# A change to a kernel

A Trainium2 kernel in raw Bass. Each change is traced through the code before it is run; then its result is given, and at the end why.

## The inputs

From the reference program:

~~~python
kernel_name = 'mk_gps_d2_gnn_r8_9f1b54'
~~~

The reference program's inputs, by name, type and shape:

~~~text
x: float32 [6250, 256]
src: int32 [206250]
dst: int32 [206250]
edge_type_16: int32 [206250]
L0_gnn_W: float32 [256, 256]
L0_gnn_attn_l: float32 [1, 8, 32]
L0_gnn_attn_r: float32 [1, 8, 32]
L0_gnn_bias: float32 [256]
L0_mix_Wqkv: float32 [256, 768]
L0_mix_Wproj: float32 [256, 256]
L0_mix_bproj: float32 [256]
L0_mix_ln_g: float32 [256]
L0_mix_ln_b: float32 [256]
L0_mix_Wg1: float32 [256, 64]
L0_mix_bg1: float32 [64]
L0_mix_Wg2: float32 [64, 256]
L0_mix_bg2: float32 [256]
L0_ffn_gamma: float32 [256]
L0_ffn_beta: float32 [256]
L0_ffn_Wr: float32 [256, 8]
L0_ffn_br: float32 [8]
L0_ffn_W1: float32 [8, 256, 512]
L0_ffn_b1: float32 [8, 512]
L0_ffn_W2: float32 [8, 512, 256]
L0_ffn_b2: float32 [8, 256]
L1_gnn_basis: float32 [8, 256, 256]
L1_gnn_comp: float32 [16, 8]
L1_gnn_root: float32 [256, 256]
L1_gnn_bias: float32 [256]
L1_mix_Wq: float32 [256, 256]
L1_mix_Wkv: float32 [512, 256]
L1_mix_Wproj: float32 [256, 256]
L1_mix_bproj: float32 [256]
L1_ffn_router_w: float32 [8, 256]
L1_ffn_w1: float32 [8, 256, 256]
L1_ffn_b1: float32 [8, 256]
L1_ffn_w2: float32 [8, 256, 256]
L1_ffn_b2: float32 [8, 256]
~~~

## The kernel

This version passes the check below. Parts that the changes do not touch are left out, as marked.

~~~python
from contextlib import ExitStack, contextmanager
import concourse.bass as bass
from concourse import mybir
P = 128
G = 8
R = 7
LAG = 4
GE = G * P
C = 256
KC = C // P
HEADS = 8
D = C // HEADS
REL = 16
NE = 8
U = 4
# ... lines 16 to 28 left out
AX = mybir.AxisListType
# ... lines 30 to 32 left out
ds = bass.ds
# ... lines 34 to 74 left out
def normalise_stats(nc, name, src, mean, rstd, eps, NB, twice=False, width=C, rstd_twice=None, six=None):
# ... lines 76 to 79 left out
    with ExitStack() as c:
# ... lines 81 to 84 left out
        spread = c.enter_context(nc.sbuf_tensor(name + "_spread", [P, n, NB], F32))
# ... lines 86 to 89 left out
        with nc.Block() as block:
            @block.vector
            def _(v):
# ... lines 93 to 96 left out
                v.tensor_tensor(tmp[:, 1, :], six[:, :, 1], six[:, :, 4], ALU.subtract)
# ... lines 98 to 117 left out
def opening(nc, z, S, k, mean, rstd, rstd2, ratio, wqc):
# ... lines 119 to 125 left out
    with ExitStack() as c:
        sem = c.enter_context(semaphores(nc, "op_"))
        sb = lambda n, s, d=F32: c.enter_context(nc.sbuf_tensor("op_" + n, s, d))
# ... lines 129 to 180 left out
        with nc.Block() as block:
# ... lines 182 to 233 left out
            def _(p):
# ... lines 235 to 239 left out
                p.iota(limit[:], [[0, 1]], base=0, channel_multiplier=P,
# ... lines 241 to 245 left out
                p.iota(iotas[:], [[1, P]], base=0, channel_multiplier=0)
                p.iota(k.pair_group[:], [[1, nch * P]], base=0, channel_multiplier=0)
                p.iota(gid[:], [[P, nch]], base=0, channel_multiplier=1,
                       allow_small_or_imprecise_dtypes=True)
                p.iota(blockno[:], [[1, NB - 1]], base=1, channel_multiplier=0,
                       allow_small_or_imprecise_dtypes=True)
                p.iota(place_i[:], [[0, 1]], base=0, channel_multiplier=1)
                p.iota(k.place[:], [[0, 1]], base=0, channel_multiplier=1,
                       allow_small_or_imprecise_dtypes=True).then_inc(made, 1)
                p.wait_ge(ready, 1)
                for q, (lo, hi) in enumerate(spans):
                    p.wait_ge(scaled, q + 1)
                    for b in range(lo, hi):
                        if b >= 4:
                            p.wait_ge(turned, b - 3)
                        p.tensor_scalar(st[:, b % 4, 0:C], xv[:, b, 0:C], mean[:, b:b + 1], rstd2[:, b:b + 1],
                                        ALU.subtract, ALU.mult).then_inc(staged, 1)
# ... lines 263 to 319 left out
            def _(v):
# ... lines 321 to 329 left out
                v.tensor_reduce(counts[:], below[:], AX.X, ALU.add)
                v.drain()
                v.tensor_copy(counti[:], counts[:]).then_inc(cvt, 1)
                def stats(q):
# ... lines 334 to 339 left out
                    v.tensor_tensor(tmp[:, 1, lo:hi], six[:, lo:hi, 1], six[:, lo:hi, 4], ALU.subtract)
# ... lines 341 to 369 left out
                v.tensor_copy(k.iota[:], iotas[:])
# ... lines 371 to 377 left out
                for b in range(NB):
# ... lines 379 to 397 left out
                    if b == tables_at:
# ... lines 399 to 407 left out
                        v.tensor_reduce(tables[:], hit[:], AX.X, ALU.add)
# ... lines 409 to 412 left out
                    if b == rows_at:
                        v.wait_ge(held, 16)
                        v.tensor_tensor(hold[:], hold[:], parts[:].to_broadcast([P, z.CHUNKS * GE]), ALU.bitwise_and)
# ... lines 416 to 418 left out
                        v.tensor_scalar(k.pair_node[:], blocks[:], float(P), None, ALU.mult)
                        v.tensor_tensor(k.pair_group[:], k.pair_group[:], k.pair_block[:], ALU.subtract)
# ... lines 421 to 440 left out
        with nc.Block() as block:
            @block.gpsimd
            def _(p):
                for b in range(NB):
# ... lines 445 to 448 left out
                    p.tensor_scalar(st[:, b % 4, 0:C], xv[:, b, 0:C], mean[:, b:b + 1], rstd[:, b:b + 1],
                                    ALU.subtract, ALU.mult).then_inc(normed, 1)
# ... lines 451 to 497 left out
            def _(v):
                v.wait_ge(top_turned, 1)
                for kc in range(KC):
                    v.tensor_reduce(top[:, kc:kc + 1], psT[:, 0, kc * P:(kc + 1) * P], AX.X, ALU.max)
# ... lines 502 to 505 left out
                v.tensor_reduce(lows[:], k.a12[:].rearrange("p (b a) -> p b a", a=A2)[:, :, 0:HEADS], AX.X, ALU.min)
                v.drain()
                v.tensor_reduce(low[:, 0:1], lows[:], AX.X, ALU.min).then_inc(lowed, 1)
                v.wait_ge(low_turned, 1)
                v.tensor_reduce(lowest[:, 0:1], psT[0:1, 1, 0:P], AX.X, ALU.min)
                v.tensor_reduce(lowest[:, 1:2], psT[0:1, 1, 0:P], AX.X, ALU.min).then_inc(low_known, 1)
                v.memset(cbd[:], 0.0)
                v.wait_ge(known, 1)
                for b in range(NB):
                    if b >= 4:
                        v.wait_ge(summed, b - 3)
                    v.tensor_tensor(ek[:, b % 4, :], kn[:, b * C:(b + 1) * C], psK[:, 0, 0:C], ALU.subtract
                                    ).then_inc(less, 1)
                    if b % 3 == 2:
                        v.tensor_scalar(st[:, b % 4, 0:C], xv[:, b, 0:C], mean[:, b:b + 1], rstd[:, b:b + 1],
                                        ALU.subtract, ALU.mult).then_inc(normed_too, 1)
# ... lines 522 to 527 left out
                    if b == 8:
                        v.wait_ge(held, 80)
                        v.tensor_copy(k.dstf[:], ints)
# ... lines 531 to 583 left out
        sb = lambda n, s, d=F32: c.enter_context(nc.sbuf_tensor("mo_" + n, s, d))
# ... lines 585 to 799 left out
def attention(nc, z, k, S):
    NB = z.NB
    with ExitStack() as c:
        sem = c.enter_context(semaphores(nc, "ga_"))
        sb = lambda n, s, d=F32: c.enter_context(nc.sbuf_tensor("ga_" + n, s, d))
# ... lines 805 to 812 left out
        with nc.Block() as block:
# ... lines 814 to 820 left out
            def _(v):
# ... lines 822 to 824 left out
                for q, (lo, hi) in enumerate(parts):
                    n = hi - lo
                    v.drain()
                    v.tensor_tensor(mean[:, 0:n, :].rearrange("p b (h d) -> p b h d", d=D), heads[:, lo:hi, :, 0:D],
                                    rden[:, lo:hi, :].unsqueeze(3).to_broadcast([P, n, HEADS, D]), ALU.mult)
# ... lines 830 to 832 left out
def numbers(nc, k, sem, psN):
    with nc.Block() as block:
        @block.tensor
        def _(pe):
            pe.matmul(psN[:, 0:P], k.ones[0:1, :], k.iota[0:1, :], start=True, stop=True)
def spread_nodes(pe, k, psB, g, half):
    return pe.matmul(psB[:, half * 512:(half + 1) * 512], k.pick[:, ds(g % 64, 1)].to_broadcast([P, P]),
                     k.node_rows[:, ds(g // 64 * GE + half * 512, 512)], start=True, stop=True)
def attend(nc, z, k, S):
# ... lines 842 to 845 left out
    with ExitStack() as c:
        sem = c.enter_context(semaphores(nc, "ga_"))
        sb = lambda n, s, d=F32: c.enter_context(nc.sbuf_tensor("ga_" + n, s, d))
        ring = sb("ring", [P, R * G, HROW])
        flags = sb("flags", [GH, 2 * G * P], BF16)
        hot = sb("hot", [P, U, G, P])
# ... lines 852 to 866 left out
        psN = c.enter_context(nc.psum_tensor("ga_psN", [P, 512], F32))
# ... lines 868 to 882 left out
        iota = psN[:, 0:P].unsqueeze(1).to_broadcast([P, G, P])
        with nc.Block() as block:
            @block.vector
            def _(v):
# ... lines 887 to 893 left out
                v.tensor_tensor(left, rows[:, :, HEADS:], parts[:, :, :, 2], ALU.subtract)
                v.drain()
                v.tensor_tensor(parts[:, :, :, 1], rows[:, :, 0:HEADS], parts[:, :, :, 0], ALU.subtract)
                v.tensor_copy(parts[:, :, :, 3], left)
                v.drain()
                v.tensor_tensor(parts[:, :, :, 4], left, parts[:, :, :, 3], ALU.subtract)
                v.tensor_scalar(here[:], k.pair_node[:], k.place[:, 0:1], -1.0, ALU.add, ALU.mult)
        numbers(nc, k, sem, psN)
        with nc.Block() as block:
# ... lines 903 to 907 left out
            def _(act):
                act.sem_inc(weights, BASE - 2)
                act.sem_inc(spent, BASE - 3)
                def step(t, u, group):
# ... lines 912 to 917 left out
                    act.wait_ge(ready, group + 1)
# ... lines 919 to 921 left out
                    act.activation(sta[:], ring[:, ds(slot(group), G), HC1:HROW], ACT.Identity, bias=k.least[:, 1:2]
# ... lines 923 to 937 left out
            def _(pe):
# ... lines 939 to 941 left out
                def sum_up(t, u, part):
                    for j in part:
                        o = pe.matmul(psS[:, u % 2, 0:MROW], hot[:, u, j, :], msg[:, u % 2, j, :],
                                      start=j == 0, stop=j == G - 1)
                    return o
                def step(t, u, group, block_no):
# ... lines 948 to 953 left out
                    if n3:
                        pe.wait_ge(spent, now)
                        spread_nodes(pe, k, psB, group(3), 0)
                        spread_nodes(pe, k, psB, group(3), 1).then_inc(spread, 1)
# ... lines 958 to 962 left out
                    if n3:
                        pe.wait_ge(marked, now)
                        for j in range(G):
                            ones = hot[:, (u + 3) % U, j, :].bitcast(BF16).rearrange("p (n h) -> p n h", h=2)[:, :, 1]
# ... lines 967 to 988 left out
            def _(v):
# ... lines 990 to 994 left out
                def fade(t, u, b):
                    heads = k.xb[:, ds(b * XW, HC1)].rearrange("p (h w) -> p h w", w=HW)
                    v.tensor_tensor(heads, heads, w[:, u % 2, G, :].unsqueeze(2).to_broadcast([P, HEADS, HW]),
# ... lines 998 to 1001 left out
                def step(t, u, group, block_no):
# ... lines 1003 to 1014 left out
                    if n3:
                        lasts = k.last[:, ds(group(3) * G, G)].unsqueeze(2).to_broadcast([P, G, HEADS])
                        v.tensor_tensor(ends[:], psQ_v, lasts, ALU.mult)
                        v.tensor_tensor(peaks[:, 0, :, :], psQ_v, lasts, ALU.mult)
                    if n1:
                        v.tensor_reduce(theirs[:], psL_v[:, :, :, 2:], AX.X, ALU.add)
                        v.tensor_reduce(both[:, s1, 1, 0:G, :], psL_v, AX.X, ALU.add)
                        v.tensor_tensor(mine[:, 0:HEADS], halves[:, :, 0], halves[:, :, 1], ALU.add)
                    if n2:
                        v.tensor_reduce(red[:], psX_v.rearrange("p j h -> p h j"), AX.X, ALU.max)
                    v.drain()
                    if n1:
                        v.tensor_tensor(both[:, s1, 0, 0:G, :], ring[:, ds(slot(group(1)), G), HC1:HROW], theirs[:],
                                        ALU.add)
                        v.tensor_tensor(both[:, s1, 1, G, :], mine[:, 0:HEADS], mine[:, HEADS:], ALU.add)
                    if n3:
                        v.tensor_tensor(peaks[:, 1, :, :], ends[:], peaks[:, 0, :, :], ALU.subtract)
# ... lines 1032 to 1043 left out
                    if n2:
                        v.tensor_tensor(pieces[:, :, 1], own[:], pieces[:, :, 0], ALU.subtract).then_inc(shifts, 1)
                    if n1:
                        v.tensor_tensor(arg[:, s1, :, :], bent[:, 0, :, :], bent[:, 1, :, :], ALU.subtract).then_inc(args, 1)
                    if n0:
                        v.wait_ge(summed, now)
                    if n3:
                        v.scalar_tensor_tensor(
                            hot[:, (u + 3) % U, :, :], iota, k.pair_node[:, ds(t + 3, 1)],
                            k.dstf[:, ds(group(3) * G, G)].unsqueeze(2).to_broadcast([P, G, P]), ALU.add, ALU.is_equal
                        ).then_inc(marked, 1)
                    v.tensor_tensor_scan(scan[:], flags[:, ds((group(4) % (2 * G)) * P, P)], psI[0:GH, 0:P], -BIG,
# ... lines 1056 to 1058 left out
                    if n1:
                        g = group(1)
                        v.tensor_tensor(msg[:, s1, :, HC1:], psN[:, 0:REL].unsqueeze(1).to_broadcast([P, G, REL]),
                                        k.etf[:, ds(g * G, G)].unsqueeze(2).to_broadcast([P, G, REL]), ALU.is_equal)
                        v.wait_ge(weights, now)
                        v.scalar_tensor_tensor(
                            msg[:, s1, :, 0:HC1].rearrange("p j (h w) -> p j h w", w=HW),
                            w[:, s1, 0:G, :].unsqueeze(3).to_broadcast([P, G, HEADS, HW]), MOST,
# ... lines 1067 to 1086 left out
def relation_rows(nc, z, k, S, late):
# ... lines 1088 to 1090 left out
    with ExitStack() as c:
        sem = c.enter_context(semaphores(nc, "rr_"))
        sb = lambda n, s, d=F32: c.enter_context(nc.sbuf_tensor("rr_" + n, s, d))
# ... lines 1094 to 1125 left out
        with nc.Block() as block:
# ... lines 1127 to 1143 left out
            def _(p):
                start_at(p, BASE, staged)
                p.wait_ge(ready, 1)
                for b in range(NB):
                    p.wait_ge(summed, done(b - 4))
                    p.tensor_scalar(st[:, b % 4, 0:C], k.xb[:, b * XW:b * XW + C], k.mean[:, b:b + 1],
                                    k.rstd[:, b:b + 1], ALU.subtract, ALU.mult).then_inc(staged, 1)
# ... lines 1151 to 1257 left out
        with nc.Block() as block:
# ... lines 1259 to 1284 left out
                for m in range(KC):
                    for kc in range(KC):
                        pe.transpose(psC[:, m, kc * P:(kc + 1) * P], cs[:, kc, m * P:(m + 1) * P], k.ident[:])
                for kc in range(KC):
                    t = pe.matmul(psT[:, 0, kc * P:(kc + 1) * P], kcol[:, kc, :], k.ident[:], start=True, stop=True)
                t.then_inc(worked, 1)
                body(1, 1, 0)
                pe.wait_ge(step, 2)
                for m in range(KC):
                    for kc in range(KC):
                        t = pe.matmul(psD[:, m, 0:C], wv[:, kc, m * P:(m + 1) * P], ct[:, kc, :],
                                      start=kc == 0, stop=kc == KC - 1)
                t.then_inc(worked, 1)
                body(2, 0, 1)
                pe.wait_ge(step, 3)
                for m in range(KC):
                    for kc in range(KC):
                        t = pe.matmul(psC[:, m, 0:C], cbd[:, kc, m * P:(m + 1) * P], wp[:, kc, :],
                                      start=kc == 0, stop=kc == KC - 1)
                t.then_inc(worked, 1)
                body(3, 1, 1)
                with pe.Fori(2, NB // 2) as i:
                    body(i * 2, 0, i)
                    body(i * 2 + 1, 1, i)
                for b in range(NB // 2 * 2, NB):
                    body(b, b % 2, b // 2)
            @block.vector
            def _(v):
                v.tensor_copy(cs[:], psC[:, :, 0:C + 2])
                v.drain()
                for kc in range(KC):
                    o = v.tensor_scalar(kcol[:, kc, :], k.ones[:], cs[:, kc, C:C + 1], None, ALU.mult)
                o.then_inc(step, 1)
                v.wait_ge(worked, 1)
                v.tensor_copy(ct[:], psC[:, :, 0:C])
                v.tensor_copy(late.ksum[:], psT[:, 0, 0:C]).then_inc(step, 1)
                v.wait_ge(worked, 2)
                for kc in range(KC):
                    for q in range(P // D):
                        a = kc * P + q * D
                        o = v.tensor_copy(cbd[q * D:(q + 1) * D, kc, a:a + D],
                                          psD[q * D:(q + 1) * D, kc, a:a + D])
                o.then_inc(step, 1)
                v.wait_ge(worked, 3)
                v.tensor_copy(late.ctxw[:], psC[:, :, 0:C])
                rows = k.xb[:].rearrange("p (b f) -> p b f", f=XW)
                v.tensor_tensor(bias[:, 0, :], bias[:, 0, :], bias[:, 1, :], ALU.add)
                v.tensor_scalar(share[:], rows[:, :, HC1:], 1.0, None, ALU.max)
                v.scalar_tensor_tensor(k.src_at[:], k.src_at[:], float(REL), k.etf[:], ALU.mult, ALU.add)
                v.drain()
                v.tensor_tensor(rows[:, :, 0:C], rows[:, :, 0:C], bias[:, 0, :].unsqueeze(1).to_broadcast([P, NB, C]),
                                ALU.add)
                v.reciprocal(share[:], share[:])
                for q in range(3):
                    v.drain()
                    v.tensor_copy(late.share[:, :, q, :], share[:])
                    if q < 2:
                        v.drain()
                        v.tensor_tensor(share[:], share[:], late.share[:, :, q, :], ALU.subtract)
            @block.sync
            def _(sp):
                rows = k.y_dram.rearrange("(n r) c -> n (r c)", r=REL)
                def place(b, u):
                    sp.wait_ge(freed, done(b - 2))
                    sp.dma_start(xt[:, u, :], k.x_dram[ds(b * P, P), :]).then_inc(placed[u], 16)
                def body(b, u, i, last):
                    if not last:
                        place(b + 1, 1 - u)
                    for half in range(2):
                        width = REL * C // 2
                        sp.wait_ge(parts_in, b * YP + YP // 2 * (half + 1) + 2)
                        sp.dma_start(rows[ds(b * P, P), half * width:(half + 1) * width], y[:, half, :]
                                     ).then_inc(stored[half], 16)
                place(0, 0)
                two_at_a_time(sp, NB, body)
                for half in range(2):
                    sp.wait_ge(stored[half], 16 * NB)
def relations(nc, z, k, S, late):
    NB = z.NB
    with ExitStack() as c:
# ... lines 1365 to 1371 stand in the diff
        picked = sb("picked", [P, G, 3, REL])
        xt = sb("xt", [P, C])
        xq = sb("xq", [P, C])
        qf = sb("qf", [P, C])
        low = sb("low", [P, C])
        den = sb("den", [P, HEADS])
        psN = c.enter_context(nc.psum_tensor("rg_psN", [P, 512], F32))
        psE = c.enter_context(nc.psum_tensor("rg_psE", [P, 512], F32))
        psB = c.enter_context(nc.psum_tensor("rg_psB", [P, GE], F32))
        psL = c.enter_context(nc.psum_tensor("rg_psL", [P, 2, 512], F32))
        psS = c.enter_context(nc.psum_tensor("rg_psS", [P, 2, 512], F32))
        gathered = [sem(f"gathered{s}") for s in range(R)]
        ready, room, go, spread, spent, looked, weighted, summed = (
            sem(x) for x in ("ready", "room", "go", "spread", "spent", "looked", "weighted", "summed"))
        placed, queried, floored, powered, scaled, turned, back, out, added = (sem("q_" + x) for x in (
# ... lines 1387 to 1394 stand in the diff
        assert last + 1 < full
        with nc.Block() as block:
            report_groups(nc, z, block, k, gathered, ready, room, summed, BASE)
            gather_groups(nc, z, block, k, k.y_dram, k.src_at, ring, gathered, room, go)
            @block.scalar
            def _(act):
                def body(i):
                    act.wait_ge(out, i)
                    act.dma_start(xt[:], k.x_dram[ds((i - 1) * P, P), :]).then_inc(placed, 16)
                    act.wait_ge(floored, i)
                    act.nop()
                    act.activation(low[:], low[:], ACT.Exp).then_inc(powered, 1)
                    act.wait_ge(turned, i)
                    act.nop()
                    act.copy(xq[:], psE[:, 0:C]).then_inc(back, 1)
                act.sem_inc(out, 1)
                with act.Fori(1, last) as i:
                    body(i)
            @block.tensor
            def _(pe):
                pe.sem_inc(looked, BASE - 2)
                pe.sem_inc(summed, BASE)
                pe.sem_inc(spread, BASE - 4)
                def query(i):
                    pe.wait_ge(placed, i * 16)
                    pe.wait_ge(added, i)
                    for kc in range(KC):
                        t = pe.matmul(psE[:, 0:C], xt[:, kc * P:(kc + 1) * P], late.wq[:, kc, :],
                                      start=kc == 0, stop=kc == KC - 1)
                    t.then_inc(queried, 1)
                def turn(i):
                    pe.wait_ge(scaled, i)
                    pe.sem_inc(go, 1)
                    for kc in range(KC):
                        t = pe.transpose(psE[:, kc * P:(kc + 1) * P], qf[:, kc * P:(kc + 1) * P], k.ident[:])
                    t.then_inc(turned, 1)
                def finish(i):
                    pe.wait_ge(back, i)
                    for kc in range(KC):
                        pe.matmul(psE[:, C:2 * C], xt[:, kc * P:(kc + 1) * P], late.root[:, kc, :],
                                  start=kc == 0, stop=False)
                    for kc in range(KC):
                        t = pe.matmul(psE[:, C:2 * C], xq[:, kc * P:(kc + 1) * P], late.ctxw[:, kc, :],
                                      start=False, stop=kc == KC - 1)
                    t.then_inc(out, 1)
                def step(t, u, group, block_no, mine, i=None):
                    early = isinstance(t, int)
                    now = t + BASE if early else pe.snap(t + BASE)
                    if i is not None and u == 3:
                        turn(i)
                    if not early or t >= 0:
                        pe.wait_ge(weighted, now)
                        pe.wait_ge(ready, mine + 1)
                        rows = ring[:, ds((mine % R) * G, G), :]
                        for j in range(G):
                            o = pe.matmul(psS[:, u % 2, 0:C], hot_w[:, u % 2, j, :], rows[:, j, :],
                                          start=j == 0, stop=j == G - 1)
                        o.then_inc(summed, 1)
                    if i is not None and u == 0:
                        query(i)
                    if not early or t + 2 >= 0:
                        for j in range(G):
                            o = pe.matmul(psL_v[:, u % 2, j, :, :], hot_t[:, u % 2, j * P:(j + 1) * P],
                                          share[:, ds(block_no(2) * 3 * REL, 3 * REL)], start=True, stop=True)
                        o.then_inc(looked, 1)
                    if i is not None and u == 3:
                        finish(i)
                    if not early or now > 0:
                        pe.wait_ge(spent, now)
                    spread_nodes(pe, k, psB, group(4), 0)
                    spread_nodes(pe, k, psB, group(4), 1).then_inc(spread, 1)
                for t in range(-4, U):
                    step(t, t % U, lambda d: one_of(pe, k.pair_group, t + d, z.NGT - 1),
                         lambda d: one_of(pe, k.pair_block, t + d, z.NB - 1),
                         one_of(pe, k.pair_group, t, z.NGT - 1) if t >= 0 else None)
                for lo, hi, more in ((1, last, True), (last, full, False)):
                    with pe.Fori(lo, hi) as i, ExitStack() as held:
                        groups = Ahead(pe, held, f"per_g{lo}_", k.pair_group, 4, U, z.NGT - 1)
                        blocks = Ahead(pe, held, f"per_b{lo}_", k.pair_block, 2, U, z.NB - 1)
                        groups.load(i * U)
                        blocks.load(i * U)
                        for u in range(U):
                            step(i * U + u, u, lambda d: groups.at(u + d), lambda d: blocks.at(u + d),
                                 one_of(pe, k.pair_group, i * U + u, z.NGT - 1), i if more else None)
            @block.vector
            def _(v):
                v.sem_inc(weighted, BASE - 1)
                v.sem_inc(spent, BASE - 4)
                v.sem_inc(added, 1)
                def add_up(t, u, b):
                    rows = k.xb[:, ds(b * XW, C)]
                    v.tensor_tensor(rows, rows, psS[:, u % 2, 0:C], ALU.add)
                def floor(i):
                    v.wait_ge(queried, i)
                    v.tensor_scalar(low[:], psE[:, 0:C], 0.0, None, ALU.min).then_inc(floored, 1)
                def query(i):
                    v.wait_ge(powered, i)
                    v.scalar_tensor_tensor(qf[:], psE[:, 0:C], 0.0, low[:], ALU.max, ALU.add)
                def measure(i):
                    v.tensor_tensor(low[:], qf[:], late.ksum[:], ALU.mult)
                def gather(i):
                    v.tensor_reduce(den[:], low[:].rearrange("p (h d) -> p h d", d=D), AX.X, ALU.add)
                def bound(i):
                    v.tensor_scalar(den[:], den[:], 1e-6, None, ALU.max)
                    v.drain()
                    v.reciprocal(den[:], den[:])
                def scale(i):
                    q = qf[:].rearrange("p (h d) -> p h d", d=D)
                    v.tensor_tensor(q, q, den[:].unsqueeze(2).to_broadcast([P, HEADS, D]), ALU.mult
                                    ).then_inc(scaled, 1)
                def add(i):
                    rows = k.xb[:, ds((i - 2) * XW, C)]
                    v.drain()
                    v.wait_ge(out, i)
                    v.tensor_tensor(rows, rows, psE[:, C:2 * C], ALU.add).then_inc(added, 1)
                def step(t, u, group, block_no, i=None, more=False, late_add=False):
                    early = isinstance(t, int)
                    now = t + BASE if early else v.snap(t + BASE)
                    n1, n2, n3 = (not early or t + q >= 0 for q in (1, 2, 3))
                    if n1:
                        v.wait_ge(looked, now)
                        if more and u == 1:
# ... lines 1517 to 1532 stand in the diff
                                        ALU.is_equal)
                    if more and u == 1:
                        measure(i)
                    if more and u == 2:
                        bound(i)
                    if not early or t >= 1:
                        v.wait_ge(summed, now)
                        add_up(t - 1, u + 1, block_no(-1))
                    if late_add and u == 0:
                        add(i)
                    v.drain()
# ... lines 1544 to 1551 stand in the diff
                                        ALU.subtract, ALU.is_equal).then_inc(spent, 1)
                for t in range(-3, U):
                    step(t, t % U, lambda d: one_of(v, k.pair_group, max(t + d, 0), z.NGT - 1),
                         lambda d: one_of(v, k.pair_block, max(t + d, 0), z.NB - 1))
                for lo, hi, more, late_add in ((1, 2, True, False), (2, last, True, True), (last, last + 1, False, True),
                                               (last + 1, full, False, False)):
                    with v.Fori(lo, hi) as i, ExitStack() as held:
                        groups = Ahead(v, held, f"rel_g{lo}_", k.pair_group, 1, U + 1, z.NGT - 1)
                        blocks = Ahead(v, held, f"rel_b{lo}_", k.pair_block, -1, U, z.NB - 1)
                        groups.load(i * U)
                        blocks.load(i * U)
                        for u in range(U):
                            step(i * U + u, u, lambda d: groups.at(u + d), lambda d: blocks.at(u + d), i, more,
                                 late_add)
                t = z.T - 1
                v.wait_ge(summed, t + 1 + BASE)
                add_up(t, t, one_of(v, k.pair_block, t, z.NB - 1))
def in_fours(eng, lo, hi, body, static=4):
    first = max(-(-lo // 4) * 4, -(-static // 4) * 4)
    last = hi // 4 * 4
    if last - first < 8:
        first = last = hi
    for i in range(lo, min(first, hi)):
        body(i, i % 4)
    if last > first:
        with eng.Fori(first // 4, last // 4) as q:
            for u in range(4):
                body(q * 4 + u, u)
    for i in range(max(last, lo), hi):
        body(i, i % 4)
def is_first(i, n):
    return isinstance(i, int) and i < n
class Plan:
    def __init__(self, nc, name, NB, c):
        half = (NB + 1) // 2
        self.blocks = [(0, half), (half, NB)]
        self.tiles = []
        at = 0
        for lo, hi in self.blocks:
            self.tiles.append((at, at + 2 * (hi - lo) + NE - 1))
            at = self.tiles[-1][1]
        self.NT = at
        sb = lambda n, s, d=F32: c.enter_context(nc.sbuf_tensor(name + n, s, d))
        self.gate = sb("gate", [P, 2, NB])
        self.pos = sb("pos", [P, 2, NB], I32)
        self.expert = sb("expert", [1, self.NT], I32)
def route(nc, z, k, name, plan, mean, rstd, routed, br, gamma, beta, probs, weights, loaded):
    NB = z.NB
    with ExitStack() as c:
        sem = c.enter_context(semaphores(nc, name + "r_"))
        sb = lambda n, s, d=F32: c.enter_context(nc.sbuf_tensor(name + n, s, d))
        wr = sb("wr", [P, KC, NE])
        brow = sb("brow", [P, NE])
        cols = sb("cols", [P, 2, KC])
        st = sb("st", [P, 2, C])
        xt = sb("xt", [P, 2, C])
        lg = sb("lg", [P, NB, NE])
        ex = sb("ex", [P, NB, NE])
        code = sb("code", [P, NB, NE])
        one = sb("one", [P, 2, NB, NE])
        both = sb("both", [P, NB, NE])
        top = sb("top", [P, 2, NB])
        who = sb("who", [P, NB])
        total = sb("total", [P, NE, NB])
        keep = sb("keep", [P, NE, NB])
        upto = sb("upto", [P, NE, NB])
        place = sb("place", [P, NB, NE])
        spot = sb("spot", [P, 2, NB])
        count = sb("count", [P, 2, NE])
        full = sb("full", [P, NE, NB])
        tiles = sb("tiles", [P, 2, NE])
        ends = sb("ends", [P, 2, NE])
        passed = sb("passed", [1, P, NE])
        which = sb("which", [1, P])
        psT = c.enter_context(nc.psum_tensor(name + "r_psT", [P, 2, 512], F32))
        psG = c.enter_context(nc.psum_tensor(name + "r_psG", [P, 512], F32))
        psP = c.enter_context(nc.psum_tensor(name + "r_psP", [P, 512], F32))
        psA = c.enter_context(nc.psum_tensor(name + "r_psA", [P, 512], F32))
        got, staged, turned, back, logits, e_arg, e_done, chosen, counted = (sem(x) for x in (
            "got", "staged", "turned", "back", "logits", "e_arg", "e_done", "chosen", "counted"))
# ... lines 1632 to 1637 left out
        with nc.Block() as block:
# ... lines 1639 to 1688 left out
            def _(v):
# ... lines 1690 to 1694 left out
                def body(b, u, i, last):
                    v.wait_ge(turned, done(b - 2))
                    v.tensor_scalar(st[:, u, :], k.xb[:, ds(b * XW, C)], mean[:, ds(b, 1)], rstd[:, ds(b, 1)],
                                    ALU.subtract, ALU.mult).then_inc(staged, 1)
                two_at_a_time(v, NB, body)
                wide = lambda t: t.unsqueeze(2).to_broadcast([P, NB, NE])
                number = k.iota[:, 0:NE].unsqueeze(1).to_broadcast([P, NB, NE])
# ... lines 1702 to 1704 left out
                if br is not None:
                    v.tensor_tensor(lg[:], psG_v, brow[:].unsqueeze(1).to_broadcast([P, NB, NE]), ALU.add)
# ... lines 1707 to 1709 left out
                v.tensor_reduce(top[:, 0, :], lg[:], AX.X, ALU.max)
                v.drain()
                v.tensor_tensor(ex[:], lg[:], wide(top[:, 0, :]), ALU.subtract).then_inc(e_arg, 1)
                if probs:
                    v.wait_ge(e_done, 1)
                    v.tensor_reduce(top[:, 1, :], ex[:], AX.X, ALU.add)
# ... lines 1716 to 1721 left out
                for q in range(2):
                    v.drain()
                    v.tensor_reduce(top[:, q, :], lg[:], AX.X, ALU.max)
# ... lines 1725 to 1729 left out
                    v.tensor_reduce(who[:], code[:], AX.X, ALU.min)
                    v.drain()
                    v.tensor_tensor(one[:, q, :, :], number, wide(who[:]), ALU.is_equal)
# ... lines 1733 to 1738 left out
                for q in range(2):
                    v.tensor_tensor(code[:], one[:, q, :, :], ex[:], ALU.mult)
                    v.drain()
                    v.tensor_reduce(plan.gate[:, q, :], code[:], AX.X, ALU.add)
# ... lines 1743 to 1759 left out
                for q, (lo, hi) in enumerate(plan.blocks):
                    v.tensor_tensor(full[:, :, 0:hi - lo],
                                    count[:, q, :].unsqueeze(2).to_broadcast([P, NE, hi - lo]),
                                    k.iota[:, 0:hi - lo].unsqueeze(1).to_broadcast([P, NE, hi - lo]), ALU.is_gt)
                    v.drain()
                    v.tensor_reduce(tiles[:, q, :], full[:, :, 0:hi - lo], AX.X, ALU.add)
                    v.drain()
                    v.tensor_tensor_scan(ends[:, q, :], k.ones[:, 0:NE], tiles[:, q, :], 0.0, ALU.mult, ALU.add)
                v.tensor_tensor(upto[:], upto[:], total[:], ALU.subtract)
                v.drain()
                v.tensor_tensor(tiles[:], ends[:], tiles[:], ALU.subtract)
                for q, (lo, hi) in enumerate(plan.tiles):
                    v.tensor_tensor(passed[:, lo:hi, :], ends[0:1, q, :].unsqueeze(1).to_broadcast([1, hi - lo, NE]),
                                    k.iota[0:1, 0:hi - lo].unsqueeze(2).to_broadcast([1, hi - lo, NE]), ALU.is_le)
                v.drain()
                for q, (lo, hi) in enumerate(plan.blocks):
                    v.scalar_tensor_tensor(upto[:, :, lo:hi],
                                           tiles[:, q, :].unsqueeze(2).to_broadcast([P, NE, hi - lo]), float(P),
                                           upto[:, :, lo:hi], ALU.mult, ALU.add)
                v.tensor_reduce(which[:, 0:plan.NT], passed[:, 0:plan.NT, :], AX.X, ALU.add)
# ... lines 1780 to 1785 left out
                for q in range(2):
                    v.tensor_tensor(code[:], one[:, q, :, :], place[:], ALU.mult)
                    v.drain()
                    v.tensor_reduce(spot[:, q, :], code[:], AX.X, ALU.add)
                    v.drain()
                v.tensor_copy(plan.pos[:], spot[:])
def experts(nc, z, k, name, mean, rstd, w1d, b1d, w2d, b2d, routed, br, gamma, beta, tokens, probs, six=None, result=None):
# ... lines 1793 to 1795 left out
    with ExitStack() as c:
        sem = c.enter_context(semaphores(nc, name))
        sb = lambda n, s, d=F32: c.enter_context(nc.sbuf_tensor(name + n, s, d))
# ... lines 1799 to 1833 left out
        with nc.Block() as block:
# ... lines 1835 to 1978 left out
            def _(v):
                start_at(v, BASE, rowed, summed, y_made, mixed)
                def make_row(b, u):
# ... lines 1982 to 1984 left out
                    v.tensor_scalar(row[:, u % 4, :], rows, mean[:, ds(b, 1)], rstd[:, ds(b, 1)], ALU.subtract,
# ... lines 1986 to 2040 left out
def graph_network(nc, S, out):
# ... lines 2042 to 2045 left out
    with ExitStack() as c:
        sb = lambda n, s, d=F32: c.enter_context(nc.sbuf_tensor(n, s, d))
        k.xb = sb("xb", [P, NB * XW])
        k.ident = sb("ident", [P, P])
        k.iota = sb("iota", [P, P])
        k.ones = sb("ones", [P, P])
        k.before = sb("before", [P, P])
# ... lines 2053 to 2057 left out
        k.dstf = sb("dstf", [P, z.COLS])
# ... lines 2059 to 2062 left out
        k.pair_node = sb("pair_node", [P, z.NCH * P])
# ... lines 2064 to 2164 left out
~~~

## The check

Each version is built for the chip and then run in the instruction-level simulator with its race detector on. The run must end, and the outputs must be finite and agree with the reference within bounds. A version can fail by a data race, a semaphore race, a deadlock, NaN or inf, wrong values, a read of memory that it has not written, or a refusal by the build. The simulator fills memory that was never written with NaN and refuses most reads of bytes that still belong to an earlier tile.

## Change 1, to the kernel above

~~~diff
--- before.py
+++ after.py
@@ -1365,7 +1365,8 @@
         sem = c.enter_context(semaphores(nc, "rg_"))
         sb = lambda n, s, d=F32: c.enter_context(nc.sbuf_tensor("rg_" + n, s, d))
         ring = sb("ring", [P, R * G, C])
-        hot = sb("hot", [P, 2, G, P])
+        away = sb("away", [P, G])
+        w = sb("w", [P, G])
         hot_w = sb("hot_w", [P, 2, G, P])
         hot_t = sb("hot_t", [P, 2, GE], BF16)
         rel = sb("rel", [P, 2, G, REL])
@@ -1387,8 +1388,6 @@
             "placed", "queried", "floored", "powered", "scaled", "turned", "back", "out", "added"))
         psL_v = psL[:, :, 0:G * 3 * REL].rearrange("p u (j q r) -> p u j q r", j=G, q=3)
         share = late.share[:].rearrange("p b q r -> p (b q r)")
-        w = psN[:, 2 * P:2 * P + G]
-        iota = psN[:, 0:P].unsqueeze(1).to_broadcast([P, G, P])
         numbers(nc, k, sem, psN)
         full = z.T // U
         last = NB + 1
@@ -1517,16 +1516,15 @@
                             floor(i)
                         v.tensor_tensor(picked[:], psL_v[:, (u + 1) % 2, :, :, :],
                                         rel[:, (u + 1) % 2, :, :].unsqueeze(2).to_broadcast([P, G, 3, REL]), ALU.mult)
-                        v.scalar_tensor_tensor(
-                            hot[:, (u + 1) % 2, :, :], iota, k.pair_node[:, ds(t + 1, 1)],
-                            k.dstf[:, ds(group(1) * G, G)].unsqueeze(2).to_broadcast([P, G, P]), ALU.add, ALU.is_equal)
                     if more and u == 1:
                         query(i)
                     if more and u == 2:
                         gather(i)
                     v.drain()
                     if n1:
-                        v.tensor_reduce(w, picked[:].rearrange("p j q r -> p j (q r)"), AX.X, ALU.add)
+                        v.tensor_scalar(away[:], k.dstf[:, ds(group(1) * G, G)], k.pair_node[:, ds(t + 1, 1)], None,
+                                        ALU.subtract)
+                        v.tensor_reduce(w[:], picked[:].rearrange("p j q r -> p j (q r)"), AX.X, ALU.add)
                     if n2:
                         v.tensor_tensor(rel[:, u % 2, :, :], psN[:, 0:REL].unsqueeze(1).to_broadcast([P, G, REL]),
                                         k.etf[:, ds(group(2) * G, G)].unsqueeze(2).to_broadcast([P, G, REL]),
@@ -1544,8 +1542,10 @@
                     if more and u == 2:
                         scale(i)
                     if n1:
-                        v.tensor_tensor(hot_w[:, (u + 1) % 2, :, :], hot[:, (u + 1) % 2, :, :], w.unsqueeze(2).to_broadcast([P, G, P]),
-                                        ALU.mult).then_inc(weighted, 1)
+                        for j in range(G):
+                            o = v.tensor_scalar(hot_w[:, (u + 1) % 2, j, :], k.iota[:], away[:, j:j + 1], w[:, j:j + 1],
+                                                ALU.is_equal, ALU.mult)
+                        o.then_inc(weighted, 1)
                     if n3:
                         v.wait_ge(spread, now)
                         v.tensor_scalar(hot_t[:, (u + 3) % 2, :], psB[:], k.pair_node[:, ds(t + 3, 1)], k.place[:, 0:1],
~~~

### Trace

1. The hunks, in the diff's order:
 - SBUF allocations of `relations`: `hot` [P,2,G,P] goes. `away` [P,G] and `w` [P,G] come, both F32 by the default of `sb`. Tensors after `ring` move.
 - Aliases: `w` (a view of `psN` columns 256 to 263) and `iota` (a view of `psN` columns 0 to 127) go.
 - Vector `step`, before the first drain: the `scalar_tensor_tensor` into `hot[:, (u+1)%2]` goes.
 - Vector `step`, after the first drain: a `tensor_scalar` into `away` is added, and the reduce now writes the SBUF `w[:]`.
 - Vector `step`, after the second drain: one `tensor_tensor` into `hot_w[:, (u+1)%2]` becomes G = 8 `tensor_scalar` calls, with `weighted` raised by the last.

2. Space. `hot` took 2*8*128*4 = 8192 bytes per partition. `away` and `w` take 32 bytes each before padding. Use falls, so no allocation can fail for size.

3. Names. Does anything in `relations` still use `hot`, `iota` or the PSUM `w`? The PE uses `hot_w`, `hot_t`, `rel`-derived `psL`, `share` and `ring`. The ScalarE body uses `xt`, `low`, `xq` and `psE`. In the vector step, `rel` is formed from `psN[:, 0:REL]`, which names `psN` directly. `numbers(nc, k, sem, psN)` is still called, so those columns are still written by the PE in an earlier block. The removed names have no reader left in the printed function.

4. Meaning. Old: `hot = ((iota + pair_node) == dstf)`, and then `hot * w` broadcast over the 128 nodes. New: `away = dstf - pair_node`, and then `(k.iota == away[:, j]) * w[:, j]`. Is the operand order of the subtraction right? `tensor_scalar(away, dstf, pair_node, None, subtract)` takes the tensor minus the scalar, the sense in which `tensor_scalar(st, xv, mean, rstd, subtract, mult)` normalises. For `pair_node` = 256 and `dstf` = 300, old equality holds at column 44; new `away` is 44, matched at column 44. For an edge outside the block, say `dstf` = 100, `away` = -156 and no column of 0..127 matches, so the row is zero as before. `pair_node` is a multiple of P and `dstf` an integer node number, so fp32 subtraction is exact at these magnitudes.

5. Does `k.iota` hold the same row in every partition? It is filled from `iotas`, made by `p.iota(iotas[:], [[1, P]], base=0, channel_multiplier=0)`: column n holds n with no dependence on the partition. `v.tensor_copy(k.iota[:], iotas[:])` copies it in `opening`. The old `iota` was `ones[0:1]` transposed times `iota[0:1]`, the same row spread to all partitions by the PE. The values agree. `route` also reads `k.iota` over all partitions, so the tensor is intended to persist; no printed line in between overwrites it.

6. Legality of the new operands. `away` call: SBUF input [P,8], pointer scalar [P,1] F32, second scalar None. `hot_w` call: SBUF input `k.iota[:]` [P,128], output [P,128], pointer scalars `away[:, j:j+1]` and `w[:, j:j+1]`. The Trainium skill's page on DVE scalar operands requires two pointer scalars of one instruction to share a dtype; both are F32. All start at partition 0, so the two-quadrant hang condition cannot arise. Offsets are multiples of 4 bytes. The dynamic `ds(t + 1, 1)` and `ds(group(1) * G, G)` are the same expressions as in the removed call, so the indices stay as they were in bounds.

7. Read after write of `away` and `w` on the Vector engine. Vector page warnings say a freshly reduced [P,1] value can be read stale by the next operation as a scalar. The order in a step is: first `v.drain()`, write `away`, write `w`, write `rel`, possibly `measure` or `bound`, `add_up`, possibly `add`, second `v.drain()`, possibly `scale`, then the eight `hot_w` calls. The second drain stands unconditionally between, and it waits for the engine to go idle. This closes for the u = 0, 1, 2, 3 variants alike.

8. Write after read. `away` and `w` have a single slot where `hot` had two. Can step t+1 overwrite them before step t's eight calls have read them? Step t+1 first issues `picked`, then reaches its first `v.drain()`, and only then writes `away` and `w`. All eight reads are before that drain. At the joins of the `Fori` loops the same sequence runs, so a middle trip (t = 4i+3 to 4i+4) and the last trip behave alike. `picked` is read by the reduce before the second drain and rewritten in the next step after it. The single slot is enough.

9. First trips. `n1` is t+1 >= 0. At t = -3 and -2 neither `away` nor `hot_w` is touched. At t = -1, u = 3: `away` is written with `pair_node` column 0 and the group of pair 0, then `hot_w` slot 0 is filled over j = 0..7, each with all 128 columns. At t = 0, slot 1 is filled. Each slot is written wholly before the PE reads it, and no removed `hot` write was its only source. No unwritten byte is read.

10. `weighted`. The vector block starts it with BASE-1, and each `n1` step adds one. After t = -1 it is BASE, which is what the PE's step 0 waits for (`now` = 0 + BASE). After t = 0 it is BASE+1. Only the last of the eight calls increments: does this cover the first seven? The PSUM page of the Trainium skill gives the VectorE queue as strict FIFO and says an attached update fires on completion of its instruction. The eight have the same size and the increment belongs to j = 7, so the earlier seven finish before it. The count per step is unchanged.

11. `hot_w` against the PE. At step t the vector engine writes slot (u+1)%2, last read by the PE in step t-1. For t >= 1 it has passed `v.wait_ge(summed, now)` with `now` = t + BASE. `summed` begins at BASE and gets one per PE step t >= 0, on the last of its matmuls, so t + BASE means steps 0..t-1 are finished. At t = 1 that is BASE+1, after step 0, whose slot 0 is about to be rewritten. MATMULs complete in program order, so the increment covers all eight. No race appears on j = 0, since the wait comes before the whole loop.

12. The removed block had no semaphore wait or increment of its own, and the wait on `looked` still guards `picked`. The wait on `spread` before `hot_t` is untouched. No wait cycle is added.

13. PSUM. The reduce no longer writes `psN` and no new access goes to PSUM. Bank sharing with the PE in this block does not grow.

14. GpSimd. `hot_w` now has one SBUF input in fp32, so it may run in a 2-port mode and lock GpSimd out of the shared pair during the instruction, delaying software descriptor generation for the gathers. The lock is held per instruction, and no instruction waits on a semaphore while executing, so this is delay, not a deadlock.

15. Addresses. Tensors after `ring` sit about 8 KiB lower. The lines of `gather_groups` and `report_groups` are left out, but they take tensor handles. The preceding function's `sync` body waits for `16 * NB` on each `stored[half]`, so its stores have ended by then.

16. Weighing. The riskiest new accesses are the pointer-scalar reads of the single-slot `away` and `w`; the second `v.drain()` orders them after the writes, and the next step's first `v.drain()` orders the rewrite after them. Values, counts and slots agree. The forecast is a pass, with small doubt left for the omitted lines.

Verdict before the run: it passes the check (chance of passing: 94 in 100).

### Result

The version passed the check. It also gave the right result on a Trainium2 chip.

## Why change 1 passed

A near version failed with a data race:

~~~text
RaceCondition: Single-core race (core 0)
WRITE(rg_away) without proper synchronization with prior op READ(rg_away) which is DVE instruction #6696, but this WRITE is only synchronized with DVE instructions through #6695.
Prior Instruction I-33094 : DVE TensorScalarPtr out=[dt.float32@rg_hot_w_set:[[2048, 128], [1, 128]]] in=[dt.float32@iota_set:[[128, 128], [1, 128]], dt.float32@rg_away_set:[[8, 128], [1, 1]], dt.float32@rg_w_set:[[8, 128], [1, 1]]] op0=AluOpType.is_equal reverse0=False op1=AluOpType.mult reverse1=False apply_transpose=False is_tensor_scalar_addr=False is_scalar_tensor_tensor=False is_tensor_tensor_scan=False negate_second_output=False 
[cut]
~~~

From that version to this one:

~~~diff
--- before.py
+++ after.py
@@ -1517,6 +1517,4 @@
                         v.tensor_tensor(picked[:], psL_v[:, (u + 1) % 2, :, :, :],
                                         rel[:, (u + 1) % 2, :, :].unsqueeze(2).to_broadcast([P, G, 3, REL]), ALU.mult)
-                        v.tensor_scalar(away[:], k.dstf[:, ds(group(1) * G, G)], k.pair_node[:, ds(t + 1, 1)], None,
-                                        ALU.subtract)
                     if more and u == 1:
                         query(i)
@@ -1525,4 +1523,6 @@
                     v.drain()
                     if n1:
+                        v.tensor_scalar(away[:], k.dstf[:, ds(group(1) * G, G)], k.pair_node[:, ds(t + 1, 1)], None,
+                                        ALU.subtract)
                         v.tensor_reduce(w[:], picked[:].rearrange("p j q r -> p j (q r)"), AX.X, ALU.add)
                     if n2:
~~~

The weak place is the single slot of `away` and `w`. Eight calls at the end of a step, `v.tensor_scalar(hot_w[:, (u + 1) % 2, j, :], k.iota[:], away[:, j:j+1], w[:, j:j+1], ...)`, read them, and the next step rewrites them on the same engine. Here both rewrites stand after the next step's first `v.drain()`, so the earlier reads are finished. The second, unconditional `v.drain()` puts the new values in place before the eight calls read them as pointer scalars.

The near version issued the write of `away` before that first drain, just after `picked`. The message names the pair: WRITE(rg_away) against the read by DVE instruction #6696, a TensorScalarPtr that writes `rg_hot_w` and reads `rg_away` and `rg_w`, with the write ordered only through #6695. Moving those two lines below `v.drain()` is the whole difference.

The deciding rule is read from the message and the repair: the race detector does not count queue order on DVE as ordering a write after an earlier read, and a drain between them is enough. The Vector page supports the caution for read-after-write on one engine, where it measured stale scalars; it gives no measurement for this write-after-read. Whether the near version would go wrong on the chip is not run.

The trace in hindsight. Step 8 decided it: the eight reads of one step come before the next step's first `v.drain()`, and both writes after it. Step 7 closed the opposite direction with the second drain.

Step 11 is incomplete in its reach, having worked only t >= 1, but the t = -1 and t = 0 writes precede any PE read of their slots: PE step 0, which reads slot 0, waits for `weighted` at BASE, and PE step 1, which reads slot 1, waits for BASE+1. The printed counts of steps 10 and 11 hold: `weighted` goes from BASE-1 to BASE at t = -1, and `summed` reaches BASE+1 after PE step 0.

Step 3 has one false phrase: `psL` is not derived from `rel`; the PE forms it from `hot_t` and `share`, and `rel` is written and read only on the Vector engine. Its conclusion that the removed names have no reader still holds. Step 15 rested partly on the left-out `gather_groups` and `report_groups`, and step 5 on no overwrite of `k.iota` in printed lines; the passing runs on simulator and chip settle these doubts about values.

To carry over. When a double-buffered vector scratch is replaced by a single-slot one, check that a drain or wait stands between the last read in one step and the rewrite in the next, even when both run on the Vector engine.
